# A change to a kernel

A Trainium2 kernel in Tile for eight cores. Each change is traced through the code before it is run; then its result is given, and at the end why.

## The inputs

From the reference program:

~~~python
kernel_name = 'mk_adaln_d1_jaxref_r4_f38356'
_drawn_inputs = setup_float32
def setup_float32(seed: int=0):
    np.random.seed(seed)
    _w = jnp.asarray
    def _L0_attn_setup():
        import jax, jax.numpy as jnp
        import numpy as np
        HEADS = 16
        DIM_HEAD = 64
        SCALE = DIM_HEAD ** (-0.5)
        key = jax.random.key(0)
        k1, k2, k3 = jax.random.split(key, 3)
        B, N, D = (4, 1024, 256)
        inner = HEADS * DIM_HEAD
        x = jax.random.normal(k1, (B, N, D), dtype=jnp.float32)
        w_qkv = jax.random.normal(k2, (D, 3 * inner), dtype=jnp.float32) * D ** (-0.5)
        w_out = jax.random.normal(k3, (inner, D), dtype=jnp.float32) * inner ** (-0.5)
        b_out = jnp.zeros((D,), dtype=jnp.float32)
        return {'x': x, 'w_qkv': w_qkv, 'w_out': w_out, 'b_out': b_out}
    _L0_attn_in = _L0_attn_setup()
    def _L0_ffn_setup():
        import jax, jax.numpy as jnp
        import numpy as np
        B, S, F, E, K = (4, 256, 256, 8, 2)
        H = 4 * F
        key = jax.random.key(0)
        ks = jax.random.split(key, 7)
        def xavier(k, shape):
            fan_in, fan_out = (shape[-2], shape[-1])
            scale = jnp.sqrt(6.0 / (fan_in + fan_out))
            return jax.random.uniform(k, shape, jnp.float32, -scale, scale)
        return {'x': jax.random.normal(ks[0], (B, S, F), jnp.float32), 'Wg': xavier(ks[1], (F, E)), 'bg': jnp.zeros((E,), jnp.float32), 'W1': xavier(ks[2], (E, F, H)), 'b1': jnp.zeros((E, H), jnp.float32), 'W2': xavier(ks[3], (E, H, F)), 'b2': jnp.zeros((E, F), jnp.float32)}
    _L0_ffn_in = _L0_ffn_setup()
    _L0_c = _w((lambda *s: np.random.randn(*s).astype(np.float32) * 0.05)(1, 256))
    _L0_wmod = _w((lambda *s: np.random.randn(*s).astype(np.float32) * 0.05)(256, 6 * 256) * 256 ** (-0.5))
    _d = {'L0_attn_x': _L0_attn_in['x'], 'L0_attn_w_qkv': _L0_attn_in['w_qkv'], 'L0_attn_w_out': _L0_attn_in['w_out'], 'L0_attn_b_out': _L0_attn_in['b_out'], 'L0_ffn_Wg': _L0_ffn_in['Wg'], 'L0_ffn_bg': _L0_ffn_in['bg'], 'L0_ffn_W1': _L0_ffn_in['W1'], 'L0_ffn_b1': _L0_ffn_in['b1'], 'L0_ffn_W2': _L0_ffn_in['W2'], 'L0_ffn_b2': _L0_ffn_in['b2'], 'L0_c': _L0_c, 'L0_wmod': _L0_wmod}
    _x0 = _d['L0_attn_x']
    _d['L0_attn_x'] = jax.random.normal(jax.random.fold_in(jax.random.key(0), 1), (1, 4096, 256), dtype=_x0.dtype)
    del _x0
    return _d
def setup_float32(seed=0):
    import zlib
    import numpy as np
    out = dict(_drawn_inputs(seed))
    spreads = {'L0_attn_b_out': (0.0, 0.32),
     'L0_ffn_bg': (0.0, 0.504),
     'L0_ffn_b1': (0.0, 0.512),
     'L0_ffn_b2': (0.0, 0.417)}
    factors = {}
    for name, (base, spread) in spreads.items():
        noise = np.random.default_rng([zlib.crc32(name.encode()), seed]).standard_normal(out[name].shape)
        drawn = base * np.exp(spread * noise) if base else spread * noise
        out[name] = jnp.asarray(drawn.astype(out[name].dtype))
    for name, factor in factors.items():
        out[name] = (out[name] * factor).astype(out[name].dtype)
    return out
def setup_inputs():
    return {k: jnp.asarray(v).astype(jnp.bfloat16) for k, v in setup_float32(0).items()}
~~~

## The kernel

This version passes the check below.

~~~python
import concourse.bass as bass
import concourse.mybir as mybir
from contextlib import ExitStack
from concourse.replica_groups import get_cc_xor_peer_info
BF = mybir.dt.bfloat16
F16 = mybir.dt.float16
F32 = mybir.dt.float32
I32 = mybir.dt.int32
ALU = mybir.AluOpType
ACT = mybir.ActivationFunctionType
AX = mybir.AxisListType
ET = mybir.EngineType
ALL = [list(range(8))]
NE = 8
def input_shard_spec():
    return {"L0_attn_x": (None, ("core_a", "core_b", "hbm"), None)}
def kernel(tc, ins, outs):
    nc = tc.nc
    V, S, T, G, SY = nc.vector, nc.scalar, nc.tensor, nc.gpsimd, nc.sync
    x, wqkv, wout, bout = (ins["L0_attn_x"], ins["L0_attn_w_qkv"], ins["L0_attn_w_out"], ins["L0_attn_b_out"])
    Wg, bg, W1, b1, W2, b2 = (ins["L0_ffn_" + k] for k in ("Wg", "bg", "W1", "b1", "W2", "b2"))
    cvec, wmod = ins["L0_c"], ins["L0_wmod"]
    out = outs[0]
    es = ExitStack()
    with es:
        P1 = es.enter_context(tc.sbuf_pool(name="const", bufs=1))
        es2 = ExitStack()
        E1 = es2.enter_context(tc.sbuf_pool(name="early", bufs=1))
        E2 = es2.enter_context(tc.sbuf_pool(name="earlyw", bufs=5))
        def sb(shape, dt, name):
            return P1.tile(shape, dt, name=name)
        def eb(shape, dt, name):
            return E1.tile(shape, dt, name=name)
        x_sb = eb([128, 4, 256], BF, "x_sb")
        x_r = x[0].rearrange("(c p) d -> p c d", p=128)
        SY.dma_start(out=x_sb[:, 0:2], in_=x_r[:, 0:2])
        S.dma_start(out=x_sb[:, 2:4], in_=x_r[:, 2:4])
        c_sb = eb([2, 128], BF, "c_sb")
        SY.dma_start(out=c_sb[:], in_=cvec[0].rearrange("(k p) -> k p", p=128))
        wm = eb([128, 2, 1536], BF, "wm")
        wm_r = wmod[:, :].rearrange("(k p) c -> p k c", p=128)
        SY.dma_start(out=wm[:, :, 0:768], in_=wm_r[:, :, 0:768])
        wq_r = wqkv[:, :].rearrange("(k p) c -> p k c", p=128)
        wqk = [[eb([128, 2, 512], BF, f"w{'qk'[i]}{h}") for h in range(2)] for i in range(2)]
        def load_qk(h):
            for i in range(2):
                SY.dma_start(out=wqk[i][h][:], in_=wq_r[:, :, i * 1024 + h * 512:i * 1024 + (h + 1) * 512])
        load_qk(0)
        SY.dma_start(out=wm[:, :, 768:1536], in_=wm_r[:, :, 768:1536])
        load_qk(1)
        bo = eb([128, 256], BF, "bo")
        SY.dma_start(out=bo[:], in_=bout[:].rearrange("(o d) -> o d", o=1).to_broadcast([128, 256]))
        wg = eb([128, 2, 8], BF, "wg")
        SY.dma_start(out=wg[:], in_=Wg[:, :].rearrange("(k p) e -> p k e", p=128))
        bgt = eb([1, 8], BF, "bgt")
        SY.dma_start(out=bgt[:], in_=bg[:].rearrange("(o d) -> o d", o=1))
        b1r = eb([64, 128], BF, "b1r")
        SY.dma_start(out=b1r[:], in_=b1[:, :].rearrange("e (c p) -> (e c) p", p=128))
        b2t = eb([8, 256], BF, "b2t")
        SY.dma_start(out=b2t[:], in_=b2[:, :])
        wv = eb([128, 2, 1024], BF, "wv")
        SY.dma_start(out=wv[:], in_=wq_r[:, :, 2048:3072])
        wo = eb([128, 8, 256], BF, "wo")
        SY.dma_start(out=wo[:], in_=wout[:, :].rearrange("(j p) c -> p j c", p=128))
        w1 = [sb([128, 2, 1024], BF, f"w1_{e}") for e in range(8)]
        w2 = [sb([128, 8, 256], BF, f"w2_{e}") for e in range(8)]
        def load_expert(e):
            return [SY.dma_start(out=w1[e][:], in_=W1[e].rearrange("(k p) h -> p k h", p=128)),
                    SY.dma_start(out=w2[e][:], in_=W2[e].rearrange("(k p) f -> p k f", p=128))]
        load_expert(0)
        Ye = [sb([128, 2, 512], BF, f"Ye{e}") for e in range(4)]
        ident = sb([128, 128], BF, "ident")
        G.memset(ident[:], 0.0)
        G.affine_select(out=ident[:], in_=ident[:], compare_op=ALU.not_equal, fill=1.0, base=0,
                        pattern=[[-1, 128]], channel_multiplier=1)
        onesq = sb([128, 128], BF, "onesq")
        V.memset(onesq[:], 1.0)
        wide = sb([128, 512], BF, "wide")
        V.memset(wide[:], 1.0)
        avg = sb([128, 128], BF, "avg")
        V.memset(avg[:], 1.0 / 256.0)
        eps = sb([128, 1], F32, "eps")
        V.memset(eps[:], 1e-5)
        tri = sb([128, 128], BF, "tri")
        G.affine_select(out=tri[:], in_=onesq[:], compare_op=ALU.is_gt, fill=0.0, base=0, pattern=[[1, 128]], channel_multiplier=-1)
        ones8 = sb([128, 8], F32, "ones8")
        V.memset(ones8[:], 1.0)
        tg = sb([128, 4, 2, 2], F32, "tg")
        G.iota(tg[:, :, :, 0], pattern=[[128, 4], [0, 2]], base=0, channel_multiplier=1, allow_small_or_imprecise_dtypes=True)
        iota8 = sb([128, 8], F32, "iota8")
        G.iota(iota8[:], pattern=[[1, 8]], base=0, channel_multiplier=0, allow_small_or_imprecise_dtypes=True)
        iotaf = sb([128, 1024], F16, "iotaf")
        G.iota(iotaf[:], pattern=[[1, 1024]], base=0, channel_multiplier=0, allow_small_or_imprecise_dtypes=True)
        cbd = eb([128, 8, 128], BF, "cbd")
        G.memset(cbd[:], 0.0)
        def rstd_of(mv, n, tile):
            lv = E2.tile([128, n], F32, name="lv")
            S.activation(out=lv[:], in_=mv, func=ACT.Ln, bias=eps[:, 0:1])
            S.activation(out=tile[:], in_=lv[:], func=ACT.Exp, scale=-0.5)
        PA = es2.enter_context(tc.psum_pool(name="psA", bufs=1))
        def bank(tag, dt=F32, bufs=1, name=None):
            return PA.tile([128, 512 if dt is F32 else 1024], dt, name=name or ("b_" + tag), tag=tag, bufs=bufs)
        def mod_cols(pm, js):
            for i, j in enumerate(js):
                for k in range(2):
                    T.matmul(pm[:, i:i + 1], lhsT=wm[:, k, j * 128:(j + 1) * 128], rhs=sc[:, k:k + 1], start=(k == 0), stop=(k == 1))
        def spin(n, tag, bufs=1):
            pd = bank(tag, bufs=bufs, name="spin")
            for _ in range(n):
                T.matmul(pd[:], lhsT=onesq[:], rhs=wide[:], start=True, stop=True)
        sg = eb([128, 2], F32, "sg")
        sc = eb([128, 2], BF, "sc")
        scb = eb([128, 2, 128], BF, "scb")
        modT = eb([128, 4], F32, "modT")
        st = eb([128, 4, 6], F32, "st1")
        mv = eb([128, 4, 2], F32, "mv1")
        r1 = eb([128, 4], F32, "r1")
        xh = eb([128, 4, 256], BF, "xh")
        hT = [eb([128, 512], BF, f"hT{k}") for k in range(2)]
        def front():
            spin(4, "u")
            S.preload_act_table_set("natural_log_exp_and_others")
            ps = bank("t", BF)
            T.transpose(ps[:, 0:2], c_sb[:], ident[0:2, 0:2])
            S.activation(out=sg[:], in_=ps[:, 0:2], func=ACT.Exp, scale=-1.0)
            spin(4, "u")
            for c in range(4):
                V.bn_stats(out=st[:, c, :], in_=x_sb[:, c, :])
                if c == 1:
                    V.tensor_scalar(out=sg[:], in0=sg[:], scalar1=1.0, scalar2=None, op0=ALU.add)
                if c == 2:
                    V.reciprocal(out=sg[:], in_=sg[:])
            V.tensor_tensor(out=sc[:], in0=ps[:, 0:2], in1=sg[:], op=ALU.mult)
            for c in range(4):
                V.bn_aggr(out=mv[:, c, :], in_=st[:, c, :])
            rstd_of(mv[:, :, 1], 4, r1)
            pm = bank("c", bufs=2, name="pm")
            mod_cols(pm, range(4))
            ga_rows(0)
            ga_rows(1)
            V.tensor_copy(out=modT[:, 0:2], in_=pm[:, 0:2])
            V.tensor_scalar(out=modT[:, 2:4], in0=pm[:, 2:4], scalar1=1.0, scalar2=None, op0=ALU.add)
            spin(2, "u")
            for c in range(4):
                V.tensor_scalar(out=xh[:, c, :], in0=x_sb[:, c, :], scalar1=mv[:, c, 0:1], scalar2=r1[:, c:c + 1],
                                op0=ALU.subtract, op1=ALU.mult)
            ga_rows(2)
            ga_rows(3)
            for i in range(2):
                pth = bank("tu"[i], BF, name="pth")
                for c in range(2):
                    for k in range(2):
                        T.transpose(pth[:, k * 256 + c * 128:k * 256 + (c + 1) * 128], xh[:, 2 * i + c, k * 128:(k + 1) * 128], ident[:])
                spin(2, "c", 2)
                for k in range(2):
                    dst, src = hT[k][:, i * 256:(i + 1) * 256], pth[:, k * 256:(k + 1) * 256]
                    if i:
                        V.tensor_scalar(out=dst, in0=src, scalar1=modT[:, 2 + k:3 + k], scalar2=modT[:, k:k + 1], op0=ALU.mult, op1=ALU.add)
                    else:
                        S.activation(out=dst, in_=src, func=ACT.Identity, scale=modT[:, 2 + k:3 + k], bias=modT[:, k:k + 1])
        JS = [range(0, 4), range(4, 6), range(6, 8)]
        qs = eb([128, 8, 8], F32, "qs")
        qr = eb([128, 8, 8], F32, "qr")
        eq, qn, ek = {}, {}, {}
        pctx = {}
        pay = [eb([128, 64 * len(js)], BF, f"pay{g}") for g, js in enumerate(JS)]
        allc = [eb([128, 8, 64 * len(js)], BF, f"allc{g}") for g, js in enumerate(JS)]
        bad = eb([128, 3], F32, "bad")
        SETS = (slice(0, 4), slice(4, 6), slice(6, 8))
        def project(i, w):
            pq = bank("mm", bufs=4, name="pqk")
            if i < 4:
                for k in range(2):
                    T.matmul(pq[:], lhsT=hT[k][:, i * 128:(i + 1) * 128], rhs=wqk[w][0][:, k, :], start=(k == 0), stop=(k == 1))
            else:
                g, p = divmod(i - 4, 2)
                for cc_ in range(2):
                    c = 2 * p + cc_
                    for k in range(2):
                        T.matmul(pq[:, cc_ * 256:(cc_ + 1) * 256], lhsT=hT[k][:, c * 128:(c + 1) * 128], rhs=wqk[w][1][:, k, g * 256:(g + 1) * 256],
                                 start=(k == 0), stop=(k == 1))
            e = E2.tile([128, 8, 64], BF, name=("eq", "ek")[w])
            S.activation(out=e[:].rearrange("p s d -> p (s d)"), in_=pq[:], func=ACT.Exp, scale=(0.125, 1.0)[w])
            (eq, ek)[w][i] = e
        def q_sum(i):
            V.tensor_reduce(out=qs[:, i], in_=eq[i][:], axis=AX.X, op=ALU.add)
            V.reciprocal(out=qr[:, i], in_=qs[:, i])
            qn[i] = E2.tile([128, 8, 64], BF, name="q_n")
        def q_scale(i, eng, a=0, b=8):
            eng.tensor_tensor(out=qn[i][:, a:b], in0=eq[i][:, a:b], in1=qr[:, i, a:b].unsqueeze(2).to_broadcast([128, b - a, 64]), op=ALU.mult)
        def context(g, c):
            i, o = (c, 0) if g == 0 else (2 + 2 * g + c // 2, (c % 2) * 4)
            if c == 0:
                pctx[g] = bank("c", bufs=2, name=f"pctx{g}")
            for j in range(len(JS[g])):
                for r in range(2):
                    T.matmul(pctx[g][64 * r:64 * r + 64, j * 64:(j + 1) * 64], lhsT=ek[i][:, o + 2 * j + r, :],
                             rhs=qn[i][:, o + 2 * j + r, :], start=(c == 0 and j == 0), stop=(c == 3), skip_group_check=True)
        def range_mark(g):
            smin = E2.tile([128, 1], F32, name="smin")
            V.tensor_reduce(out=smin[:], in_=qs[:, SETS[g]], axis=AX.XY, op=ALU.min)
            V.tensor_scalar(out=bad[:, g:g + 1], in0=smin[:], scalar1=1e-25, scalar2=1e30, op0=ALU.is_lt, op1=ALU.mult)
        def payload(g, cc):
            S.activation(out=pay[g][:], in_=pctx[g][:, 0:64 * len(JS[g])], func=ACT.Identity, bias=bad[:, g:g + 1])
            cc.remote_dma_broadcast_einops(allc[g][:], pay[g][:], remote_sem=cc.sems[g], repeat="R p f -> S p R f")
        wvT = eb([128, 8, 256], BF, "wvT")
        g_sb = eb([128, 8, 256], BF, "g_sb")
        m_sb = eb([128, 2, 256], BF, "m_sb")
        ga = eb([128, 256], F32, "ga")
        wog = eb([128, 8, 256], BF, "wog")
        bog = eb([128, 256], BF, "bog")
        live = {}
        def g_part(g, pg):
            js = JS[g]
            for i, j in enumerate(js):
                T.matmul(pg[i // 2][:, (i % 2) * 256:(i % 2 + 1) * 256], lhsT=cbd[:, j, :], rhs=wog[:, j, :], start=True, stop=True)
            for b in range(len(pg)):
                j0 = js[0] + 2 * b
                if g == 2:
                    S.activation(out=g_sb[:, j0, :], in_=pg[b][:, 0:256], func=ACT.Copy)
                    V.tensor_copy(out=g_sb[:, j0 + 1, :], in_=pg[b][:, 256:512])
                else:
                    S.activation(out=g_sb[:, j0:j0 + 2, :].rearrange("p j c -> p (j c)"), in_=pg[b][:], func=ACT.Copy)
        def m_js(js):
            pM = live["pM"]
            for j in js:
                for k in range(2):
                    T.matmul(pM[:, k * 256:(k + 1) * 256], lhsT=wvT[:, j, k * 128:(k + 1) * 128], rhs=g_sb[:, j, :],
                             start=(j == 0 and k == 0), stop=(j == 7), skip_group_check=True)
        def x1_first():
            pa = live["pa"]
            for c in range(4):
                T.matmul(pa[c // 2][:, (c % 2) * 256:(c % 2 + 1) * 256], lhsT=ident[:], rhs=x_sb[:, c, :], start=(c % 2 == 0), stop=False, skip_group_check=True)
        def x1_first_t():
            px = live["px"]
            for f in range(2):
                for c in range(4):
                    T.matmul(px[f][:, c * 128:(c + 1) * 128], lhsT=x_sb[:, c, f * 128:(f + 1) * 128], rhs=ident[:], start=(c == 0), stop=False, skip_group_check=True)
        def x1_last():
            pa, px, pM = live["pa"], live["px"], live["pM"]
            for k in range(2):
                S.activation(out=m_sb[:, k, :], in_=pM[:, k * 256:(k + 1) * 256], func=ACT.Copy)
            x1_first()
            x1_first_t()
            for c in range(4):
                for k in range(2):
                    T.matmul(pa[c // 2][:, (c % 2) * 256:(c % 2 + 1) * 256], lhsT=hT[k][:, c * 128:(c + 1) * 128], rhs=m_sb[:, k, :],
                             start=False, stop=(k == 1), skip_group_check=True)
            for f in range(2):
                for k in range(2):
                    T.matmul(px[f][:], lhsT=m_sb[:, k, f * 128:(f + 1) * 128], rhs=hT[k][:], start=False, stop=(k == 1), skip_group_check=True)
        DI = mybir.DependencyInfo
        DC, DR = mybir.DependencyClass, mybir.DependencyReason
        SYNC, NS = DI(DC.Sync, DR.DATA), DI(DC.NoSync, DR.DATA)
        ok = eb([128, 8], F32, "ok")
        ok2 = eb([128, 8], F32, "ok2")
        ks = eb([128, 8], F32, "ks")
        okc = eb([128, 1], BF, "okc")
        kr = eb([128, 8], F32, "kr")
        def normalize(g, src3):
            s0, n = slice(JS[g][0], JS[g][-1] + 1), len(JS[g])
            i = V.tensor_reduce(out=ks[:, s0], in_=src3, axis=AX.X, op=ALU.add)
            if g == 2:
                V.tensor_scalar(out=ok[:], in0=ks[:], scalar1=1e-25, scalar2=None, op0=ALU.is_ge)
            V.reciprocal(out=kr[:, s0], in_=ks[:, s0])
            if g == 2:
                V.scalar_tensor_tensor(out=ok2[:], in0=ks[:], scalar=1e25, in1=ok[:], op0=ALU.is_le, op1=ALU.mult)
            for lo in (0, 64):
                V.tensor_tensor(out=cbd[lo:lo + 64, s0, lo:lo + 64], in0=src3[lo:lo + 64],
                                in1=kr[lo:lo + 64, s0].unsqueeze(2).to_broadcast([64, n, 64]), op=ALU.mult)
                if g == 2 and lo == 0:
                    with nc.allow_low_precision("sums of at most eight ones"):
                        V.tensor_reduce(out=okc[:], in_=ok2[:], axis=AX.X, op=ALU.add)
            return i
        def total(g):
            pcs = bank("c", bufs=2, name="pcs")
            n = 64 * len(JS[g])
            for r in range(8):
                T.matmul(pcs[:, 0:n], lhsT=ident[:], rhs=allc[g][:, r, :], start=(r == 0), stop=(r == 7))
            return pcs[:, 0:n].rearrange("p (j d) -> p j d", d=64)
        flg = eb([1, 1], I32, "flg")
        modB = sb([128, 4], F32, "modB")
        gbc = sb([128, 2], F32, "gbc")
        wgm = eb([128, 2, 8], BF, "wgm")
        wgc = eb([128, 2, 8], BF, "wgc")
        sbb = eb([128, 2, 128], BF, "sbb")
        bgb = eb([128, 8], F32, "bgb")
        b1T = sb([128, 64], F32, "b1T")
        b2g = sb([128, 2, 8], F32, "b2g")
        ptv = {}
        def wv_transpose(h):
            ptv[h] = bank("tu"[h], BF, name="ptv")
            for jj in range(4):
                for k in range(2):
                    j = 4 * h + jj
                    T.transpose(ptv[h][:, jj * 256 + k * 128:jj * 256 + (k + 1) * 128], wv[:, k, j * 128:(j + 1) * 128], ident[:])
        def wv_copy(h):
            S.activation(out=wvT[:, 4 * h:4 * h + 4, :].rearrange("p j d -> p (j d)"), in_=ptv[h][:], func=ACT.Copy)
        gr = eb([128, 256], F32, "gr")
        gs = eb([128, 256], F32, "gs")
        def ga_rows(step):
            if step == 0:
                for k in range(2):
                    G.tensor_copy(out=scb[:, k, :], in_=sc[:, k:k + 1].to_broadcast([128, 128]))
            if step == 1:
                pg = bank("t", name="pga")
                for k in range(2):
                    T.matmul(pg[:, 0:256], lhsT=scb[:, k, :], rhs=wm[:, k, 512:768], start=(k == 0), stop=(k == 1))
                S.activation(out=gr[:], in_=pg[:, 0:256], func=ACT.Copy)
            if step == 2:
                V.tensor_scalar(out=gs[:], in0=gr[:], scalar1=0.0, scalar2=-0.5, op0=ALU.is_ge, op1=ALU.add)
            if step == 3:
                V.scalar_tensor_tensor(out=gr[:], in0=gr[:], scalar=4.0, in1=gs[:], op0=ALU.mult, op1=ALU.mult)
            if step == 4:
                V.scalar_tensor_tensor(out=ga[:], in0=gr[:], scalar=0.5, in1=gs[:], op0=ALU.max, op1=ALU.mult)
                G.tensor_tensor(out=bog[:], in0=bo[:], in1=ga[:], op=ALU.mult)
        def add_bog():
            V.tensor_tensor(out=x_sb[:], in0=x_sb[:], in1=bog[:].unsqueeze(1).to_broadcast([128, 4, 256]), op=ALU.add)
        def scale_wo(eng, a, b):
            eng.tensor_tensor(out=wog[:, a:b, :], in0=wo[:, a:b, :], in1=ga[:].unsqueeze(1).to_broadcast([128, b - a, 256]), op=ALU.mult)
        pmod = {}
        def second_mod_a():
            pm2 = pmod["pm2"] = bank("u", name="pm2")
            mod_cols(pm2, (6, 7, 8, 9, 10, 11))
        gsg = eb([128, 2], F32, "gsg")
        gmg = eb([128, 2], F32, "gmg")
        def second_mod_v(step):
            pm2 = pmod["pm2"]
            if step == 0:
                V.tensor_copy(out=modB[:, 0:2], in_=pm2[:, 0:2])
                V.tensor_scalar(out=modB[:, 2:4], in0=pm2[:, 2:4], scalar1=1.0, scalar2=None, op0=ALU.add)
                V.tensor_scalar(out=gsg[:], in0=pm2[:, 4:6], scalar1=0.0, scalar2=-0.5, op0=ALU.is_ge, op1=ALU.add)
            else:
                V.scalar_tensor_tensor(out=gmg[:], in0=pm2[:, 4:6], scalar=4.0, in1=gsg[:], op0=ALU.mult, op1=ALU.mult)
                V.scalar_tensor_tensor(out=gbc[:], in0=gmg[:], scalar=0.5, in1=gsg[:], op0=ALU.max, op1=ALU.mult)
        def second_mod_b():
            for k in range(2):
                G.tensor_scalar(out=wgm[:, k, :], in0=wg[:, k, :], scalar1=modB[:, 2 + k:3 + k], scalar2=None, op0=ALU.mult)
                G.tensor_copy(out=sbb[:, k, :], in_=modB[:, k:k + 1].to_broadcast([128, 128]))
        def second_mod_c():
            pb = bank("c", bufs=2, name="pbg")
            for k in range(2):
                T.matmul(pb[:, 8:16], lhsT=avg[:], rhs=wgm[:, k, :], start=(k == 0), stop=(k == 1))
            for k in range(2):
                T.matmul(pb[:, 0:8], lhsT=sbb[:, k, :], rhs=wg[:, k, :], start=(k == 0), stop=False)
            T.matmul(pb[:, 0:8], lhsT=wide[0:1, 0:128], rhs=bgt[:], start=False, stop=True)
            V.tensor_copy(out=bgb[:], in_=pb[:, 0:8])
            V.tensor_tensor(out=wgc[:], in0=wgm[:], in1=pb[:, 8:16].unsqueeze(1).to_broadcast([128, 2, 8]), op=ALU.subtract)
        def biases():
            pb1 = bank("t", BF, name="pb1")
            T.transpose(pb1[:, 0:64], b1r[:], ident[0:64, 0:64])
            for f in range(2):
                T.transpose(pb1[:, 64 + 8 * f:72 + 8 * f], b2t[:, f * 128:(f + 1) * 128], ident[0:8, 0:8])
            S.activation(out=b1T[:], in_=pb1[:, 0:64], func=ACT.Copy)
            for f in range(2):
                S.activation(out=b2g[:, f, :], in_=pb1[:, 64 + 8 * f:72 + 8 * f], func=ACT.Copy, scale=gbc[:, f:f + 1])
        MAN = {ET.PE, ET.Activation, ET.DVE}
        FRONT = {ET.PE, ET.Activation, ET.DVE, ET.Pool}
        with tc.collective(replica_groups=ALL, shared_outs=[a[:] for a in allc], sems=3) as cc:
            with tc.manual_schedule(engines=FRONT):
                front()
                ga_rows(4)
                for i in range(3):
                    project(i, 0)
                    q_sum(i)
                    q_scale(i, G)
                    project(i, 1)
                    if i == 0:
                        second_mod_a()
                    else:
                        second_mod_v(i - 1)
                project(3, 0)
                q_sum(3)
                q_scale(3, G)
                project(3, 1)
                range_mark(0)
                project(4, 0)
                q_sum(4)
                q_scale(4, G)
                project(5, 0)
                project(4, 1)
                project(5, 1)
                for c in range(4):
                    context(0, c)
                payload(0, cc)
                q_sum(5)
                q_scale(5, G)
                range_mark(1)
                scale_wo(V, 6, 8)
                project(6, 0)
                q_sum(6)
                q_scale(6, G)
                project(7, 0)
                q_sum(7)
                q_scale(7, V)
                range_mark(2)
                project(6, 1)
                project(7, 1)
                for c in range(4):
                    context(1, c)
                scale_wo(G, 0, 2)
                payload(1, cc)
                cc.wait_inc(cc.sems[0], 16, acquire=[allc[0][:]])
                pcs0 = total(0)
                for c in range(4):
                    context(2, c)
                payload(2, cc)
                scale_wo(G, 2, 4)
                second_mod_b()
                for e in range(4):
                    G.memset(Ye[e][:], 0.0)
                for h in range(2):
                    wv_transpose(h)
                    wv_copy(h)
                normalize(0, pcs0)
                scale_wo(V, 4, 6)
                cc.wait_inc(cc.sems[1], 16, acquire=[allc[1][:]])
                pcs1 = total(1)
                normalize(1, pcs1)
                pg1, pg2 = [bank("mm", bufs=4, name=f"pg{i}") for i in (1, 2)]
                live["pa"] = [bank("mm", bufs=4, name=f"pa{i}") for i in range(2)]
                live["pM"] = bank("u", name="pM")
                pg0 = [bank("t", name="pg"), bank("c", bufs=2, name="pg")]
                g_part(0, pg0)
                cc.wait_inc(cc.sems[2], 16, acquire=[allc[2][:]])
                pcs2 = total(2)
                arrived = normalize(2, pcs2)
                g_part(1, [pg1])
                biases()
                m_js((0, 1))
                pf = bank("t", name="pf")
                T.matmul(pf[0:1, 0:1], lhsT=okc[:], rhs=onesq[:, 0:1], start=True, stop=True)
                V.tensor_scalar(out=flg[:], in0=pf[0:1, 0:1], scalar1=1023.5, scalar2=None, op0=ALU.is_lt)
                g_part(2, [pg2])
                add_bog()
                m_js((2, 3))
                second_mod_c()
                m_js((4, 5, 6, 7))
                live["px"] = [bank("mm", bufs=4, name=f"px{i}") for i in range(2)]
        for e in range(1, 8):
            for d in load_expert(e):
                tc.add_manual_dep(d.ins, arrived.ins.name, SYNC, reason="after the exchange")
        unsafe = nc.values_load(flg[0:1, 0:1], min_val=0, max_val=1, skip_runtime_bounds_check_because="a comparison gives 0 or 1")
        with tc.If(unsafe > 0):
            with tc.sbuf_pool(name="fb", bufs=1) as FB:
                qf = FB.tile([128, 4, 1024], BF, name="qf")
                kf = FB.tile([128, 4, 1024], BF, name="kf")
                km = FB.tile([128, 8], F32, name="km")
                kn = FB.tile([128, 8], F32, name="kn")
                payf = FB.tile([128, 520], F32, name="payf")
                allf = FB.tile([128, 8, 520], F32, name="allf")
                for j in range(8):
                    pk = bank("c", bufs=2, name="pkf")
                    for k in range(2):
                        T.matmul(pk[:], lhsT=wqk[1][j // 4][:, k, (j % 4) * 128:(j % 4 + 1) * 128], rhs=hT[k][:], start=(k == 0), stop=(k == 1))
                    V.tensor_reduce(out=km[:, j:j + 1], in_=pk[:], axis=AX.X, op=ALU.max)
                    V.tensor_scalar(out=kn[:, j:j + 1], in0=km[:, j:j + 1], scalar1=-1.0, scalar2=None, op0=ALU.mult)
                    ekT = FB.tile([128, 512], BF, name="ekT", bufs=2)
                    S.activation(out=ekT[:], in_=pk[:], func=ACT.Exp, bias=kn[:, j:j + 1])
                    pt = bank("t", BF, name="ptf")
                    for c in range(4):
                        T.transpose(pt[:, c * 128:(c + 1) * 128], ekT[:, c * 128:(c + 1) * 128], ident[:])
                    V.tensor_copy(out=kf[:, :, j * 128:(j + 1) * 128], in_=pt[:, 0:512].rearrange("p (c e) -> p c e", e=128))
                for h, c in [(h, c) for h in range(2) for c in range(4)]:
                    pq = bank("c", bufs=2, name="pqf")
                    for k in range(2):
                        T.matmul(pq[:], lhsT=hT[k][:, c * 128:(c + 1) * 128], rhs=wqk[0][h][:, k, :], start=(k == 0), stop=(k == 1))
                    q3 = pq[:].rearrange("p (g d) -> p g d", d=64)
                    qm = FB.tile([128, 8], F32, name="qm", bufs=2)
                    V.tensor_reduce(out=qm[:], in_=q3, axis=AX.X, op=ALU.max)
                    qd = FB.tile([128, 8, 64], F32, name="qd", bufs=1)
                    V.tensor_tensor(out=qd[:], in0=q3, in1=qm[:].unsqueeze(2).to_broadcast([128, 8, 64]), op=ALU.subtract)
                    S.activation(out=qd[:], in_=qd[:], func=ACT.Exp, scale=0.125)
                    V.tensor_reduce(out=qm[:], in_=qd[:], axis=AX.X, op=ALU.add)
                    V.reciprocal(out=qm[:], in_=qm[:])
                    V.tensor_tensor(out=qf[:, c, h * 512:(h + 1) * 512].rearrange("p (g d) -> p g d", d=64), in0=qd[:],
                                    in1=qm[:].unsqueeze(2).to_broadcast([128, 8, 64]), op=ALU.mult)
                for j in range(8):
                    pc = bank("t", name="pcf")
                    for c in range(4):
                        T.matmul(pc[:, 0:128], lhsT=kf[:, c, j * 128:(j + 1) * 128], rhs=qf[:, c, j * 128:(j + 1) * 128], start=(c == 0), stop=(c == 3))
                    for lo in (0, 64):
                        V.tensor_copy(out=payf[lo:lo + 64, j * 64:(j + 1) * 64], in_=pc[lo:lo + 64, lo:lo + 64])
                V.tensor_copy(out=payf[:, 512:520], in_=km[:])
                with tc.collective(replica_groups=ALL, shared_outs=[allf[:]], sems=1) as cf:
                    cf.remote_dma_broadcast_einops(allf[:], payf[:], remote_sem=cf.sems[0], repeat="R p f -> S p R f")
                    cf.wait_inc(cf.sems[0], 16, acquire=[allf[:]])
                mm_ = FB.tile([128, 8], F32, name="mm_")
                V.tensor_copy(out=x_sb[0:1, 0, 0:1], in_=x_sb[0:1, 0, 0:1])
                wr = FB.tile([128, 8, 8], F32, name="wr")
                acc = FB.tile([128, 8, 64], F32, name="acc")
                tm = FB.tile([128, 8, 64], F32, name="tm")
                V.tensor_reduce(out=mm_[:], in_=allf[:, :, 512:520].rearrange("p r j -> p j r"), axis=AX.X, op=ALU.max)
                V.tensor_tensor(out=wr[:], in0=allf[:, :, 512:520], in1=mm_[:].unsqueeze(1).to_broadcast([128, 8, 8]), op=ALU.subtract)
                S.activation(out=wr[:], in_=wr[:], func=ACT.Exp)
                for r in range(8):
                    dst = tm if r else acc
                    V.tensor_tensor(out=dst[:], in0=allf[:, r, 0:512].rearrange("p (j d) -> p j d", d=64),
                                    in1=wr[:, r, :].unsqueeze(2).to_broadcast([128, 8, 64]), op=ALU.mult)
                    if r:
                        V.tensor_tensor(out=acc[:], in0=acc[:], in1=tm[:], op=ALU.add)
                for g, js in enumerate(JS):
                    normalize(g, acc[:, js[0]:js[-1] + 1, :])
                    g_part(g, [bank("t", name="pg"), bank("c", bufs=2, name="pg")][:len(js) // 2])
                    m_js(js)
        with tc.manual_schedule(engines=MAN):
            pa, px = live["pa"], live["px"]
            pac = [pa[c // 2][:, (c % 2) * 256:(c % 2 + 1) * 256] for c in range(4)]
            st2 = eb([128, 4, 6], F32, "st2")
            mv2 = eb([128, 4, 2], F32, "mv2")
            x1T = eb([128, 2, 512], BF, "x1T")
            x1_last()
            spin(2, "c", 2)
            for f in range(2):
                S.activation(out=x1T[:, f, :], in_=px[f][:], func=ACT.Copy)
            for c in range(4):
                V.bn_stats(out=st2[:, c, :], in_=pac[c])
            for c in range(4):
                V.bn_aggr(out=mv2[:, c, :], in_=st2[:, c, :])
            r2 = eb([128, 4], F32, "r2")
            rstd_of(mv2[:, :, 1], 4, r2)
            pl = bank("t", name="pl")
            for c in range(4):
                for k in range(2):
                    T.matmul(pl[:, c * 8:(c + 1) * 8], lhsT=x1T[:, k, c * 128:(c + 1) * 128], rhs=wgc[:, k, :], start=(k == 0), stop=(k == 1))
            spin(7, "c", 2)
            L = eb([128, 4, 8], F32, "L")
            V.tensor_tensor(out=L[:], in0=pl[:, 0:32].rearrange("p (c e) -> p c e", e=8), in1=r2[:].unsqueeze(2).to_broadcast([128, 4, 8]), op=ALU.mult)
            V.tensor_tensor(out=L[:], in0=L[:], in1=bgb[:].unsqueeze(1).to_broadcast([128, 4, 8]), op=ALU.add)
            nmr = eb([128, 4], F32, "nmr")
            V.scalar_tensor_tensor(out=nmr[:], in0=mv2[:, :, 0], scalar=-1.0, in1=r2[:], op0=ALU.mult, op1=ALU.mult)
            m8 = sb([128, 4, 8], F32, "m8")
            i8 = eb([128, 4, 8], mybir.dt.uint32, "i8")
            for c in range(4):
                V.max(out=m8[:, c, :], in_=L[:, c, :])
            for c in range(4):
                V.max_index(out=i8[:, c, :], in_max=m8[:, c, :], in_values=L[:, c, :])
            oh = sb([128, 4, 2, 8], F32, "oh")
            V.tensor_tensor(out=oh[:], in0=iota8[:].unsqueeze(1).unsqueeze(1).to_broadcast([128, 4, 2, 8]),
                            in1=i8[:, :, 0:2].unsqueeze(3).to_broadcast([128, 4, 2, 8]), op=ALU.is_equal)
            dl = sb([128, 4, 8], F32, "dl")
            V.tensor_tensor(out=dl[:], in0=m8[:], in1=m8[:, :, 0:1].to_broadcast([128, 4, 8]), op=ALU.subtract)
            mask = sb([128, 4, 8], BF, "mask")
            V.tensor_tensor(out=mask[:], in0=oh[:, :, 0], in1=oh[:, :, 1], op=ALU.add)
            pcn = bank("u", name="pcn")
            for c in range(4):
                T.matmul(pcn[:, 0:8], lhsT=onesq[:], rhs=mask[:, c, :], start=(c == 0), stop=(c == 3))
            pr = bank("t", name="pr")
            prk = pr[:, 0:32].rearrange("p (c e) -> p c e", e=8)
            T.matmul(pr[:, 0:32], lhsT=tri[:], rhs=mask[:].rearrange("p c e -> p (c e)"), start=True, stop=False, skip_group_check=True)
            for c in range(3):
                T.matmul(prk[:, c + 1:4, :], lhsT=onesq[:], rhs=mask[:, c:c + 1, :].to_broadcast([128, 3 - c, 8]), start=False, stop=(c == 2), skip_group_check=True)
            spin(2, "c", 2)
            posm = sb([128, 4, 8], F32, "posm")
            V.tensor_scalar(out=posm[:], in0=mask[:], scalar1=-4096.0, scalar2=4096.0, op0=ALU.mult, op1=ALU.add)
            cnt_n = sb([128, 8], I32, "cnt_n")
            cnt_o = sb([128, 8], I32, "cnt_o")
            V.tensor_scalar(out=cnt_n[:], in0=pcn[:, 0:8], scalar1=1.0, scalar2=None, op0=ALU.max)
            cinc = eb([128, 8], F32, "cinc")
            Pm0 = sb([128, 4, 512], BF, "Pm0")
            V.tensor_tensor(out=posm[:], in0=posm[:], in1=prk, op=ALU.add)
            for c in range(4):
                V.tensor_scalar(out=Pm0[:, c, :], in0=iotaf[:, 0:512], scalar1=posm[:, c, 0:1], scalar2=None, op0=ALU.is_equal)
                if c == 0:
                    V.tensor_tensor_scan(out=cinc[:], data0=ones8[:], data1=pcn[:, 0:8], initial=0.0, op0=ALU.mult, op1=ALU.add)
                if c == 1:
                    V.tensor_tensor(out=cnt_o[:], in0=cinc[:], in1=pcn[:, 0:8], op=ALU.subtract)
            rk = sb([128, 4, 8], F32, "rk")
            V.tensor_tensor(out=rk[:], in0=prk, in1=cnt_o[:].unsqueeze(1).to_broadcast([128, 4, 8]), op=ALU.add)
            xh2 = sb([128, 4, 256], BF, "xh2")
            ex = sb([128, 4, 8], F32, "ex")
            x1 = sb([128, 4, 256], F32, "x1")
            for i in range(2):
                S.activation(out=x1[:, 2 * i:2 * i + 2, :].rearrange("p c d -> p (c d)"), in_=pa[i][:], func=ACT.Copy)
            for c in range(4):
                S.activation(out=xh2[:, c, :], in_=pac[c], func=ACT.Identity, scale=r2[:, c:c + 1], bias=nmr[:, c:c + 1])
            S.activation(out=ex[:], in_=dl[:], func=ACT.Exp)
            S.preload_act_table(ACT.Gelu_apprx_tanh)
        es2.close()
        _, nreg = nc.values_load_multi_w_load_instructions(cnt_n[0:1, 0:8], engines=[ET.PE, ET.Activation, ET.DVE], min_val=1, max_val=512,
                                                          skip_runtime_bounds_check_because="a count of 512 tokens clamped to at least 1")
        _, oreg = nc.values_load_multi_w_load_instructions(cnt_o[0:1, 0:8], engines=[ET.DVE, ET.Pool], min_val=0, max_val=1024,
                                                          skip_runtime_bounds_check_because="a prefix of counts that add up to 1024")
        moves = {}
        for eng in (V, T, S):
            for e0 in (0, 4):
                mvs = eng.move_shape([eng.shape_register(e0 + i) for i in range(4)], [[(1, nreg[e0 + i])] for i in range(4)])
                for i in range(4):
                    moves[eng.engine, e0 + i] = mvs
        def dyn(eng, e, ap):
            return ap.shape_from_register(eng.shape_register(e))
        def after_move(eng, e, inst):
            tc.add_manual_dep(inst.ins, moves[eng.engine, e].ins.name, NS, reason="shape register")
        W = es.enter_context(tc.sbuf_pool(name="work", bufs=2, reuse_waits="tile"))
        F1 = es.enter_context(tc.sbuf_pool(name="ffn", bufs=1, reuse_waits="tile"))
        PF = es.enter_context(tc.psum_pool(name="psF", bufs=1, reuse_waits="tile"))
        def fb(shape, dt, name):
            return F1.tile(shape, dt, name=name)
        DP = es.enter_context(tc.tile_pool(name="dram", bufs=1, space=bass.MemoryType.DRAM))
        tab = DP.tile([1024, 2], F32, name="tab")
        YT = fb([128, 2, 1536], BF, "YT")
        GT = fb([128, 8, 512], BF, "GT")
        Yp = fb([128, 8, 256], BF, "Yp")
        y = fb([128, 4, 256], BF, "y")
        ally = fb([128, 4, 8, 256], BF, "ally")
        Pm, X, gl, gx, py = {0: Pm0}, {}, {}, {}, {}
        def build_p(e, c):
            if c == 0:
                Pm[e] = W.tile([128, 4, 512], BF, name="Pm", bufs=3)
            i = V.tensor_scalar(out=dyn(V, e, Pm[e][:, c, :]), in0=dyn(V, e, iotaf[:, 0:512]), scalar1=posm[:, c, e:e + 1], scalar2=None, op0=ALU.is_equal)
            after_move(V, e, i)
        def gather(e, s, act=False):
            k, c = divmod(s, 4)
            if s == 0:
                X[e] = W.tile([128, 2, 512], BF, name="X", bufs=2)
            if c == 0:
                gx[e, k] = PF.tile([128, 512], F32, name="gx", tag="gx", bufs=2)
            i = T.matmul(dyn(T, e, gx[e, k][:]), lhsT=xh2[:, c, k * 128:(k + 1) * 128], rhs=dyn(T, e, Pm[e][:, c, :]), start=(c == 0), stop=(c == 3))
            after_move(T, e, i)
            if c == 3 and act:
                i = S.activation(out=dyn(S, e, X[e][:, k, :]), in_=dyn(S, e, gx[e, k][:]), func=ACT.Identity, scale=modB[:, 2 + k:3 + k], bias=modB[:, k:k + 1])
                after_move(S, e, i)
            elif c == 3:
                i = V.tensor_scalar(out=dyn(V, e, X[e][:, k, :]), in0=dyn(V, e, gx[e, k][:]), scalar1=modB[:, 2 + k:3 + k], scalar2=modB[:, k:k + 1], op0=ALU.mult, op1=ALU.add)
                after_move(V, e, i)
        def layer1(e, m):
            if m == 0:
                gl[e] = W.tile([128, 8, 512], BF, name="gl", bufs=2)
            ph = PF.tile([128, 512], F32, name="ph", tag="ph", bufs=4)
            for k in range(2):
                i = T.matmul(dyn(T, e, ph[:]), lhsT=w1[e][:, k, m * 128:(m + 1) * 128], rhs=dyn(T, e, X[e][:, k, :]), start=(k == 0), stop=(k == 1))
                after_move(T, e, i)
            i = S.activation(out=dyn(S, e, gl[e][:, m, :]), in_=dyn(S, e, ph[:]), func=ACT.Gelu_apprx_tanh, bias=b1T[:, e * 8 + m:e * 8 + m + 1])
            after_move(S, e, i)
        def evac2(e, f, eng):
            dst, src = dyn(eng, e, Ye[e % 4][:, f, :]), dyn(eng, e, py[e, f][:])
            if eng is S:
                i = S.activation(out=dst, in_=src, func=ACT.Identity, scale=gbc[:, f:f + 1], bias=b2g[:, f, e:e + 1])
            else:
                i = V.tensor_scalar(out=dst, in0=src, scalar1=gbc[:, f:f + 1], scalar2=b2g[:, f, e:e + 1], op0=ALU.mult, op1=ALU.add)
            after_move(eng, e, i)
            if f == 1:
                (V if e > 5 else G).tensor_copy(out=YT[:, :, bass.ds(oreg[e], 512)], in_=Ye[e % 4][:])
        def layer2(e, f, m):
            if m == 0:
                py[e, f] = PF.tile([128, 512], F32, name="py", tag=f"py{f}" if e < 7 else "gx", bufs=1 if e < 7 else 2)
            i = T.matmul(dyn(T, e, py[e, f][:]), lhsT=w2[e][:, m, f * 128:(f + 1) * 128], rhs=dyn(T, e, gl[e][:, m, :]), start=(m == 0), stop=(m == 7))
            after_move(T, e, i)
        ppos = fb([128, 4, 2], F32, "ppos")
        pi = fb([128, 4, 2], I32, "pi")
        row = fb([128, 4, 2], I32, "row")
        tk = fb([128, 8, 2], F32, "tk")
        def gates():
            ssum = W.tile([128, 4], F32, name="ssum")
            V.tensor_reduce(out=ssum[:], in_=ex[:], axis=AX.X, op=ALU.add)
            den = W.tile([128, 4], F32, name="den")
            V.tensor_tensor(out=den[:], in0=ex[:, :, 0], in1=ex[:, :, 1], op=ALU.add)
            pp8 = W.tile([128, 4, 2, 8], F32, name="pp8")
            V.tensor_tensor(out=pp8[:], in0=oh[:], in1=rk[:].unsqueeze(2).to_broadcast([128, 4, 2, 8]), op=ALU.mult)
            V.scalar_tensor_tensor(out=den[:], in0=ssum[:], scalar=1e-8, in1=den[:], op0=ALU.mult, op1=ALU.add)
            V.tensor_reduce(out=ppos[:], in_=pp8[:], axis=AX.X, op=ALU.add)
            V.reciprocal(out=den[:], in_=den[:])
            V.tensor_copy(out=pi[:], in_=ppos[:])
            V.tensor_tensor(out=tg[:, :, :, 1], in0=ex[:, :, 0:2], in1=den[:].unsqueeze(2).to_broadcast([128, 4, 2]), op=ALU.mult)
            V.tensor_scalar(out=row[:], in0=pi[:], scalar1=127, scalar2=3, op0=ALU.bitwise_and, op1=ALU.logical_shift_left)
            V.tensor_scalar(out=pi[:], in0=pi[:], scalar1=7, scalar2=None, op0=ALU.logical_shift_right)
            V.tensor_tensor(out=row[:], in0=row[:], in1=pi[:], op=ALU.add)
            puts = []
            for c in range(4):
                for i in range(2):
                    d = G.indirect_dma_start(out=tab[:, :], out_offset=bass.IndirectOffsetOnAxis(ap=row[:, c, i:i + 1].bitcast(mybir.dt.uint32), axis=0), in_=tg[:, c, i, :], in_offset=None)
                    for q in puts:
                        tc.declare_no_dep(d.ins, q.ins, reason="every pair has a row of its own")
                    puts.append(d)
            d = SY.dma_start(out=tk[:], in_=tab[:, :].rearrange("(p b) t -> p b t", b=8))
            for q in puts:
                tc.add_manual_dep(d.ins, q.ins.name, SYNC, reason="all rows of the table")
        def scatter_matrix(b):
            V.tensor_scalar(out=GT[:, b, :], in0=iotaf[:, 0:512], scalar1=tk[:, b, 0:1], scalar2=tk[:, b, 1:2], op0=ALU.is_equal, op1=ALU.mult)
        out_r = out[0].rearrange("(r c p) d -> p c r d", c=4, p=128)
        with tc.manual_schedule(engines=MAN):
            for s in range(8):
                gather(0, s, act=(s == 7))
            for c in range(4):
                build_p(1, c)
            for s in range(8):
                layer1(0, s)
                if s < 4:
                    gather(1, 2 * s)
                    gather(1, 2 * s + 1)
                    build_p(2, s)
            gates()
            for e in range(7):
                for s in range(8):
                    layer1(e + 1, s)
                    f, q = divmod(s, 4)
                    for m in (2 * q, 2 * q + 1):
                        layer2(e, f, m)
                    if e + 2 < 8 and s < 4:
                        gather(e + 2, 2 * s)
                        gather(e + 2, 2 * s + 1)
                    if q == 3:
                        evac2(e, f, V)
                    if e + 3 < 8 and s in (4, 5):
                        build_p(e + 3, 2 * (s - 4))
                        build_p(e + 3, 2 * (s - 4) + 1)
                    if e == 5 and s >= 2:
                        scatter_matrix(s - 2)
                    if e == 6 and s < 2:
                        scatter_matrix(s + 6)
            for m in range(8):
                for f in range(2):
                    layer2(7, f, m)
            for f in range(2):
                evac2(7, f, (S, V)[f])
            warm = PF.tile([128, 512], F32, name="warm", tag="ph", bufs=4)
            for _ in range(4):
                T.matmul(warm[:], lhsT=onesq[:], rhs=wide[:], start=True, stop=True)
            po = {}
            def y_blocks(h):
                tag, n = (("py0", 1), ("py1", 1), ("gx", 2), ("gx", 2))[h]
                tr = PF.tile([128, 512], BF, name="ty", tag=tag, bufs=n)
                for bb in range(2):
                    for f in range(2):
                        b = 2 * h + bb
                        T.transpose(tr[:, bb * 256 + f * 128:bb * 256 + (f + 1) * 128], YT[:, f, b * 128:(b + 1) * 128], ident[:])
                dst = Yp[:, 2 * h:2 * h + 2, :].rearrange("p b f -> p (b f)")
                if h == 1:
                    S.activation(out=dst, in_=tr[:], func=ACT.Copy)
                else:
                    V.tensor_copy(out=dst, in_=tr[:])
            def combine(c, h):
                if h == 0:
                    po[c] = PF.tile([128, 512], F32, name="po", tag="ph", bufs=4)
                for b in (2 * h, 2 * h + 1):
                    T.matmul(po[c][:, 0:256], lhsT=GT[:, b, c * 128:(c + 1) * 128], rhs=Yp[:, b, :], start=(b == 0), stop=(b == 7))
            for h in range(4):
                y_blocks(h)
            for c in range(4):
                for h in range(4):
                    combine(c, h)
        with tc.collective(replica_groups=ALL, shared_outs=[ally[:]], sems=4) as cc:
            for c in range(4):
                V.tensor_tensor(out=y[:, c, :], in0=po[c][:, 0:256], in1=x1[:, c, :], op=ALU.add)
                for arm in tc.SwitchCoreId([ET.Pool, ET.SP], n=128):
                    rank = arm.logical % 8
                    if rank:
                        peer = get_cc_xor_peer_info(arm.logical % 128, rank)
                        mask_ = peer.peer_dma_mask
                        while mask_.bit_count() > NE:
                            mask_ &= mask_ - 1
                        cc.remote_dma(ally[:, c, rank], y[:, c, :], remote_sem=cc.sems[c], pid=peer.peer_pid,
                                      routing_id=peer.peer_routing_id, dma_engine_mask=mask_)
                    else:
                        if c == 0:
                            cc.wait_entry_barrier(synchronizes=[ally[:]])
                        G.dma_start(out=out_r[:, c, 0], in_=y[:, c])
                        cc.wait_inc(cc.sems[c], 7 * NE, acquire=[ally[:, c]])
                        SY.dma_start(out=out_r[:, c, 1:8], in_=ally[:, c, 1:8])
~~~

## The check

Each version is built for the chip and then run in the instruction-level simulator with its race detector on. The run must end, and the outputs must be finite and agree with the reference within bounds. A version can fail by a data race, a semaphore race, a deadlock, NaN or inf, wrong values, a read of memory that it has not written, or a refusal by the build. The simulator fills memory that was never written with NaN and refuses most reads of bytes that still belong to an earlier tile. Tile gives a tile its slot at its first write; tiles of one tag take their slots in the order in which the code first writes them, while other ready work may be reordered; a deadlock over slots is found when the kernel is built. The race detector takes semaphore waits and drains, with what follows from them, as order. Queue order serves between TensorE's matmuls and transposes, except in the row-tile case below; on another engine it does not order a compute instruction's write after an earlier compute instruction's read, whatever the distance. It also counts as data races, when nothing orders them, two engines on one PSUM bank and 32-partition quadrant, reads included; two matmuls from different row tiles of one tiling mode into one bank and quadrant; and two Pool instructions in which different Q7 cores both read or both write the same 16 partitions, the cores being counted from each operand's start partition. A wait on an engine's compute instruction covers its earlier compute instructions. Most reads of SBUF or PSUM bytes last written under another tensor's name are refused, padding included.

## Change 1, to the kernel above

~~~diff
--- before.py
+++ after.py
@@ -579,7 +579,7 @@
         es2.close()
         _, nreg = nc.values_load_multi_w_load_instructions(cnt_n[0:1, 0:8], engines=[ET.PE, ET.Activation, ET.DVE], min_val=1, max_val=512,
                                                           skip_runtime_bounds_check_because="a count of 512 tokens clamped to at least 1")
-        _, oreg = nc.values_load_multi_w_load_instructions(cnt_o[0:1, 0:8], engines=[ET.DVE, ET.Pool], min_val=0, max_val=1024,
+        _, oreg = nc.values_load_multi_w_load_instructions(cnt_o[0:1, 0:8], engines=[ET.DVE, ET.Pool, ET.Activation], min_val=0, max_val=1024,
                                                           skip_runtime_bounds_check_because="a prefix of counts that add up to 1024")
         moves = {}
         for eng in (V, T, S):
@@ -633,14 +633,18 @@
             i = S.activation(out=dyn(S, e, gl[e][:, m, :]), in_=dyn(S, e, ph[:]), func=ACT.Gelu_apprx_tanh, bias=b1T[:, e * 8 + m:e * 8 + m + 1])
             after_move(S, e, i)
         def evac2(e, f, eng):
-            dst, src = dyn(eng, e, Ye[e % 4][:, f, :]), dyn(eng, e, py[e, f][:])
+            if e > 5:
+                dst, src = YT[:, f, bass.ds(oreg[e], 512)], py[e, f][:]
+            else:
+                dst, src = dyn(eng, e, Ye[e % 4][:, f, :]), dyn(eng, e, py[e, f][:])
             if eng is S:
                 i = S.activation(out=dst, in_=src, func=ACT.Identity, scale=gbc[:, f:f + 1], bias=b2g[:, f, e:e + 1])
             else:
                 i = V.tensor_scalar(out=dst, in0=src, scalar1=gbc[:, f:f + 1], scalar2=b2g[:, f, e:e + 1], op0=ALU.mult, op1=ALU.add)
-            after_move(eng, e, i)
-            if f == 1:
-                (V if e > 5 else G).tensor_copy(out=YT[:, :, bass.ds(oreg[e], 512)], in_=Ye[e % 4][:])
+            if e < 6:
+                after_move(eng, e, i)
+                if f == 1:
+                    G.tensor_copy(out=YT[:, :, bass.ds(oreg[e], 512)], in_=Ye[e % 4][:])
         def layer2(e, f, m):
             if m == 0:
                 py[e, f] = PF.tile([128, 512], F32, name="py", tag=f"py{f}" if e < 7 else "gx", bufs=1 if e < 7 else 2)
@@ -700,7 +704,7 @@
                         gather(e + 2, 2 * s)
                         gather(e + 2, 2 * s + 1)
                     if q == 3:
-                        evac2(e, f, V)
+                        evac2(e, f, S if (e, f) == (6, 1) else V)
                     if e + 3 < 8 and s in (4, 5):
                         build_p(e + 3, 2 * (s - 4))
                         build_p(e + 3, 2 * (s - 4) + 1)
@@ -714,7 +718,7 @@
             for f in range(2):
                 evac2(7, f, (S, V)[f])
             warm = PF.tile([128, 512], F32, name="warm", tag="ph", bufs=4)
-            for _ in range(4):
+            for _ in range(3):
                 T.matmul(warm[:], lhsT=onesq[:], rhs=wide[:], start=True, stop=True)
             po = {}
             def y_blocks(h):
~~~

### Trace

1. The hunks in the diff's order.
 - `oreg` is now loaded on Activation as well as DVE and Pool, from `cnt_o[0:1, 0:8]`.
 - `evac2` for `e > 5` writes `YT[:, f, bass.ds(oreg[e], 512)]` straight from `py[e, f][:]`, with no shape register. For `e < 6` it keeps the `Ye` path, with the Pool copy when `f == 1`. The V copy from `Ye` for experts 6 and 7 is gone.
 - Expert 6, f = 1 is evacuated on S instead of V.
 - The warm loop runs 3 matmuls instead of 4 into tag "ph".

2. Register load. ScalarE now needs offsets for `YT` addressing. `oreg[6]` and `oreg[7]` are used on V (6,0), S (6,1), S (7,0) and V (7,1). DVE and Activation are both in the engine list, and Pool keeps its copies for e ≤ 5. The load reads `cnt_o`, which lives in `P1` and is written over all 8 columns by the V subtract. Every engine that uses an offset therefore has the value.

3. Bounds of the new write. `YT` is [128, 2, 1536], and the offset is at most 1024. The last element is 1024 + 512 = 1536, so the access stays inside row f. The destination is SBUF in BF16 and the source is PSUM in F32, with per-partition scalars `gbc[:, f:f+1]` and `b2g[:, f, e:e+1]`. Both V and S may read PSUM. The operands are legal.

4. Order of overlapping writes to `YT`. Would garbage past an expert's count spoil a neighbour? Expert 6 writes columns o6 to o6+512, and its valid part ends at o7 = o6 + n6. Expert 7 then writes o7 to o7+512, which covers everything of expert 6's tail from o7 on, since o6+512 ≤ o7+512. Expert 7's valid part ends at 1024, and `y_blocks` reads only `b*128` for b = 0..7, that is columns 0 to 1023. The final values come out right if the order holds. The offsets are registers, so Tile sees accesses to the same tile `YT` and inserts the waits: (6,f) before (7,f), across V and S as well, and Pool's copy for e = 5 before (6,f). If a count is 0 and clamped to 1, the one extra column is also overwritten or past 1024. The order question closes on values.

5. What the new source read covers. `py[e, f]` is `PF.tile([128, 512], F32, ...)`, so `py[e, f][:]` names 512 fp32 columns, one whole 2 KiB bank. Question: who writes all 512 columns under this tile before the read? The only writer is `layer2`: `T.matmul(dyn(T, e, py[e, f][:]), ..., rhs=dyn(T, e, gl[e][:, m, :]), ...)`. `dyn` is `ap.shape_from_register(eng.shape_register(e))`, and the moves give that register the shape `[(1, nreg[e])]`. The eight matmuls m = 0..7 therefore write exactly columns 0 to nreg[e]-1.

6. Size of nreg. `cnt_n` is the number of this core's 512 tokens that pick expert e, at least 1. Each token picks two of eight experts, so the counts add to 1024 and average 128. A count of 512 for expert 6 would need every token to choose it, and the same for expert 7. With random inputs and the small modulation, a typical count is of the order of 100 to 200. Taking n6 = 130 as an example, columns 130 to 511 of `py[6,0]` have no write by this tile.

7. What those columns hold for expert 6. Tags "py0" and "py1" have one buffer each, so the slot held `py[0..5, f]`, each written only up to its own count. Columns past n6 but below an earlier count belong to an earlier `py` tile. Columns past the largest count so far belong to whatever used the bank in `psA` (tags t, u, c, mm fill all eight banks, and `es2.close()` released them). In both cases the bytes lie outside what the current tile wrote. `first_mm` does not help: the Trainium skill's PSUM page says it clears the has_written bits of the bank and leaves the data.

8. What they hold for expert 7. The tag is "gx" with two buffers. The slots last held `gx` tiles, the last being `gx[7, 0]` and `gx[7, 1]`, written up to nreg[7] columns. `py[7, f]` writes the same nreg[7] columns. The rest belong to `gx` tiles of earlier experts or to `psA` tiles. The same stale read arises.

9. Did the earlier path do such a read? It read `dyn(eng, e, py[e, f][:])`, so only the written columns, into `Ye[e % 4]`, and the full-width copy then came from `Ye`. That buffer was prepared by `G.memset(Ye[e][:], 0.0)` for all four, so all 512 columns had been written under its own name. The change removes precisely this screening for experts 6 and 7. Does any other line fill `py`? There is no memset on `py`, and no matmul into it without `dyn`. The suspicion stands.

10. Whether the values would matter anyway. The check refuses most reads of bytes last written under another tensor's name, padding included, before any value is compared. That the garbage is overwritten later in `YT` therefore does not rescue the read. Even if every tile named "py" counted as one name, columns past the largest count of experts 0 to 6 would still carry `psA` tensors.

11. Remaining places. With (6,1) on S, ScalarE reads the py1 bank while V reads the py0 bank, which are different banks. S uses Identity, which already serves `evac2` for expert 7 alongside the Gelu table. The PSUM tags are unchanged, with `y_blocks` still taking py0, py1 and gx after the evacuations release them. The shorter warm loop still writes the whole of `warm`, and nothing reads it. Dropping `after_move` for e ≥ 6 is consistent, since no shape register is used there.

12. Weighing. Bounds, engine legality, order and final values all close. The full-width read of `py[6, 0][:]` meets columns nreg[6] to 511 that this tile never wrote, on every schedule, unless one expert takes all 512 tokens. The forecast is a refusal of that read at the evacuation of expert 6, f = 0.

Verdict before the run: it reads memory that it has not written, or goes out of bounds (chance of passing: 5 in 100).

### Result

The version read memory that it had not written, or went out of bounds.

~~~text
concourse.bass_interp.WorkerFailure: Worker process crashed during simulation: 1 (exit code 1), 2 (exit code 1), 3 (exit code 1), 4 (exit code 1), 5 (exit code 1), 6 (exit code 1), 7 (exit code 1), 8 (exit code 1)
Worker 1 raised RuntimeError: Attempt to read data for psum tensor py_1783 (id: 175) accessed memory that's potentially conflicting with
- pa0_597 (line 102, id: 37)
(The other workers' errors are in this exception's `raised`, and on stderr.)
~~~

## Trying a fix

Steps 5 to 7 and 12 found this fault: the full-width `py[e, f][:]` read passes column nreg[e]. The message's psum tensor py_1783 is one such bank, and the conflicting pa0_597 is its earlier "mm" tile. All 512 columns must be written under the `py` name, for expert 7 too.

~~~diff
--- before.py
+++ after.py
@@ -603,4 +603,6 @@
         Yp = fb([128, 8, 256], BF, "Yp")
         y = fb([128, 4, 256], BF, "y")
+        zw = fb([128, 128], BF, "zw")
+        G.memset(zw[:], 0.0)
         ally = fb([128, 4, 8, 256], BF, "ally")
         Pm, X, gl, gx, py = {0: Pm0}, {}, {}, {}, {}
@@ -649,5 +651,8 @@
             if m == 0:
                 py[e, f] = PF.tile([128, 512], F32, name="py", tag=f"py{f}" if e < 7 else "gx", bufs=1 if e < 7 else 2)
-            i = T.matmul(dyn(T, e, py[e, f][:]), lhsT=w2[e][:, m, f * 128:(f + 1) * 128], rhs=dyn(T, e, gl[e][:, m, :]), start=(m == 0), stop=(m == 7))
+                if e > 5:
+                    T.matmul(py[e, f][:], lhsT=zw[:], rhs=wide[:], start=True, stop=False, skip_group_check=True)
+            i = T.matmul(dyn(T, e, py[e, f][:]), lhsT=w2[e][:, m, f * 128:(f + 1) * 128], rhs=dyn(T, e, gl[e][:, m, :]),
+                         start=(m == 0 and e < 6), stop=(m == 7), skip_group_check=(e > 5))
             after_move(T, e, i)
         ppos = fb([128, 4, 2], F32, "ppos")
~~~

A matmul of the zero tile `zw` with `wide` writes exact zeros over all 512 columns of each late `py`, and the eight shaped matmuls add onto them. The tail becomes the finite bias `b2g`, which expert 7 overwrites or which lies past column 1023. New risks are the group flags, for which `pr` is a precedent, and 256 bytes per partition in the later pool, where space remains. A fault in the register-offset writes could still be hidden. Chance of passing: 84 in 100.

The patched version passed the check.

The run confirms that the widened reads of `py` for experts 6 and 7 now meet only bytes written under that name; the patched version was not run on a chip. The patch cures the fault, since the tail is now written under the `py` name, and keeps the direct path into `YT`. It adds four full-width TensorE matmuls, one Pool memset and the tile `zw`. The run does not single out the `skip_group_check` flags as needed.

## Why change 1 failed

The failing rule is the check's own: most reads of bytes last written under another tensor's name are refused. In the passing kernel `evac2` read `py` only through `dyn`, and the full-width copy came from `Ye`, which `G.memset(Ye[e][:], 0.0)` had filled.

A chip would likely be unharmed: the expert 6 tail from `oreg[7]` on is overwritten by expert 7, and the expert 7 tail starts no lower than column 1024, past the 0 to 1023 that `y_blocks` reads. Not run on a chip.

The trace in hindsight. The forecast of a refused read was right; the message does not say which expert's evacuation met it. Step 5 decided it, by setting the full-bank read against the `dyn` writes; steps 7 and 10 foresaw leftovers of `psA`. One slip, step 12: "unless one expert takes all 512 tokens" must be expert 6 itself, since the sentence concerns columns past `nreg[6]` and another expert's count does not fill that tile. The failing run leaves open whether earlier `py` tiles under the same name would also be refused, since the message lists `pa0` alone. Step 4's account of the final values holds by the code, and the patched version, which keeps the direct writes, agreed with the reference.

To carry over. When a register-shaped read of a tile becomes a full-width read, check that every column was written under that tile's own name, because register-shaped writes, such as the matmuls here, cover only the count.
